# A change to a kernel

A Trainium2 kernel in Tile for eight cores. Each change is traced through the code before it is run; then its result is given, and at the end why.

## The inputs

From the reference program:

~~~python
kernel_name = 'mk_vit_tower_d1_tok_img512_r4_bfeb8d'
~~~

The reference program's inputs, by name, type and shape, before any split over the cores:

~~~text
x: bfloat16 [64, 1, 128, 128]
L0_tok_W1_w: bfloat16 [128, 256]
L0_tok_W1_b: bfloat16 [128]
L0_tok_W1_sw: bfloat16 [128, 256]
L0_tok_W1_sb: bfloat16 [128]
L0_tok_W2_w: bfloat16 [128, 256]
L0_tok_W2_b: bfloat16 [128]
L0_tok_W2_sw: bfloat16 [128, 256]
L0_tok_W2_sb: bfloat16 [128]
L0_tok_W3_w: bfloat16 [128, 128]
L0_tok_W3_b: bfloat16 [128]
L0_tok_eps_in1: bfloat16 [256]
L0_tok_eps_out1: bfloat16 [128]
L0_tok_eps_in2: bfloat16 [256]
L0_tok_eps_out2: bfloat16 [128]
L0_attn_W_qkv: bfloat16 [128, 256]
L0_attn_W_proj: bfloat16 [128, 128]
L0_attn_b_proj: bfloat16 [128]
L0_ffn_expert_sel: bfloat16 [32, 128]
L0_ffn_keys: bfloat16 [32, 128, 128]
L0_ffn_values: bfloat16 [32, 128, 128]
~~~

## The kernel

This version passes the check below.

~~~python
import math
import numpy as np
import concourse.bass as bass
from concourse import mybir
BF = mybir.dt.bfloat16
F32 = mybir.dt.float32
AF = mybir.ActivationFunctionType
ALU = mybir.AluOpType
AX = mybir.AxisListType
TABLES = ("center", "mean", "pos_n", "pe_c", "ind_b", "swap", "live", "blk", "pos_p0", "pos_p1", "pe")
def input_shard_spec():
    return {"x": (("core_a", "core_b", "hbm"), None, None, None)}
def _constants():
    import ml_dtypes
    L, EMB = 64, 128
    pos = np.arange(L, dtype=np.float32)[:, None]
    div = np.exp(np.arange(0, EMB, 2, dtype=np.float32) * np.float32(-math.log(10000.0) / EMB))
    ang = (pos * div).astype(np.float32)
    pe = np.stack([np.sin(ang), np.cos(ang)], axis=-1).reshape(L, EMB).astype(np.float32)
    def halves(a):
        hi = a.astype(ml_dtypes.bfloat16).astype(np.float32)
        return np.concatenate([hi, a - hi], axis=0)
    k = np.arange(128)
    row, col = k[:, None], k[None, :]
    same = (row // 32) == (col // 32)
    t = {}
    t["center"] = np.eye(128) - 1.0 / 128
    t["mean"] = np.full((128, 128), 1.0 / 128)
    t["pos_n"] = (row % 64) == (col % 64)
    t["pos_p0"], t["pos_p1"] = ((row % 64) == ((2 * col + i) % 64) for i in range(2))
    t["pe"] = halves(pe)
    t["pe_c"] = halves(pe - pe.mean(axis=1, keepdims=True))
    live = same & (row % 32 < 16)
    t["live"] = live
    t["ind_b"] = (live & (col % 32 == 17)) | ((row == col) & (row % 32 == 16))
    t["swap"] = 2.0 * ((row == col) & (row % 32 < 16)) - 1.0 * (same & (row % 32 == 17) & (col % 32 == 16)) \
        - 1.0 * (same & (row % 32 == 16) & (col % 32 == 17))
    t["blk"] = (row // 64) == (col % 32 // 16)
    bf = np.concatenate([np.asarray(t[n], np.float32) for n in TABLES], axis=1)
    f32c = np.concatenate([(row % 32 == 16), np.broadcast_to(128.0 * np.arange(1, 33), (128, 32)),
                           np.where(row < 32, 128.0 * (row + 1), -1.0)], axis=1).astype(np.float32)
    return f32c, bf.astype(ml_dtypes.bfloat16)
def kernel(tc, ins, outs):
    nc = tc.nc
    ins = {k: v[tuple(slice(None) for _ in v.shape)] for k, v in ins.items()}
    out = outs[0][tuple(slice(None) for _ in outs[0].shape)]
    f32c, bfc = _constants()
    f32_d = nc.inline_tensor(f32c, name="cf32")
    bf_d = nc.inline_tensor(bfc, name="cbf")
    NE, NS = 32, 12
    PSUM = bass.MemoryType.PSUM
    NoSync = mybir.DependencyInfo(mybir.DependencyClass.NoSync, mybir.DependencyReason.DATA)
    def after(later, earlier):
        tc.add_manual_dep(later.ins, earlier.ins.name, NoSync, reason="order")
    pe_last = []
    def mmul(**kw):
        pe_last[:] = [nc.tensor.matmul(**kw)]
        return pe_last[0]
    def transpose(**kw):
        pe_last[:] = [nc.tensor.transpose(**kw)]
        return pe_last[0]
    def warm(n, bank, rhs=None, cols=512):
        for _ in range(n):
            mm = nc.tensor.matmul(out=bank[:, 0:cols], lhsT=ones[:, 0:128], rhs=ones[:, 0:cols] if rhs is None else rhs, start=True, stop=True)
            if pe_last:
                after(mm, pe_last[0])
            pe_last[:] = [mm]
    with (
        tc.tile_pool(name="const", bufs=1) as cp,
        tc.tile_pool(name="act", bufs=1) as ap,
        tc.tile_pool(name="work", bufs=2) as wp,
    ):
        last = {}
        def load(eng, o, i):
            ins_ = eng.dma_start(out=o, in_=i)
            if id(eng) in last:
                after(ins_, last[id(eng)])
            last[id(eng)] = ins_
            return ins_
        SP, ACT, POOL = nc.sync, nc.scalar, nc.gpsimd
        cb = cp.tile([128, len(TABLES) * 128], BF, name="cb")
        T = {n: cb[:, i * 128:(i + 1) * 128] for i, n in enumerate(TABLES)}
        idt = cp.tile([128, 128], BF, name="idt")
        ident = idt[:]
        ones = cp.tile([128, 512], BF, name="ones")
        nc.vector.memset(ones[:], 1.0)
        nc.gpsimd.memset(ident, 0.0)
        xs = ap.tile([128, 8, 8, 16], BF, name="xs")
        eps = cp.tile([128, 6], BF, name="eps")
        bias = cp.tile([128, 6], BF, name="bias")
        brow = cp.tile([128, 128], BF, name="brow")
        wsb = cp.tile([128, 4, 256], BF, name="wsb")
        w3 = cp.tile([128, 128], BF, name="w3")
        wpn = cp.tile([128, 128], BF, name="wpn")
        wqkv = cp.tile([128, 256], BF, name="wqkv")
        sel = cp.tile([32, 128], BF, name="sel")
        cf = cp.tile([128, 34], F32, name="cf")
        keys = cp.tile([128, NE, 128], BF, name="keys")
        vals = cp.tile([128, NE, 128], BF, name="vals")
        load(SP, xs[:].rearrange("p a b c -> p (a b c)"), ins["x"].flatten().rearrange("(p f) -> p f", p=128))
        for i in range(2):
            load(SP, eps[:, 4 + i:5 + i], ins[f"L0_tok_eps_out{i + 1}"].unsqueeze(1))
            load(POOL, eps[:, 2 * i:2 * i + 2], ins[f"L0_tok_eps_in{i + 1}"].rearrange("(h p) -> p h", h=2))
        ident_ = nc.gpsimd.affine_select(out=ident, in_=ident, compare_op=ALU.not_equal, fill=1.0, base=0, pattern=[[-1, 128]],
                                         channel_multiplier=1)
        after(ident_, last[id(POOL)])
        last[id(POOL)] = ident_
        for j, n in enumerate(("L0_tok_W1_sw", "L0_tok_W2_sw", "L0_tok_W1_w", "L0_tok_W2_w")):
            load(SP, wsb[:, j, :], ins[n])
        for i, n in ((0, "L0_tok_W1_b"), (2, "L0_tok_W1_sb"), (4, "L0_tok_W3_b"), (5, "L0_attn_b_proj")):
            load(POOL, bias[:, i:i + 1], ins[n].unsqueeze(1))
        nc.gpsimd.memset(brow[:], 0.0)
        perm = cp.tile([128, 4, 2, 16], BF, name="perm")
        for g in range(2):
            nc.gpsimd.tensor_copy(out=perm[:, :, g, :], in_=ident[:, g * 64:(g + 1) * 64].rearrange("p (r d) -> p r d", r=4))
        load(SP, w3[:], ins["L0_tok_W3_w"])
        for i, n in ((1, "L0_tok_W2_b"), (3, "L0_tok_W2_sb")):
            load(SP, bias[:, i:i + 1], ins[n].unsqueeze(1))
        load(SP, cb[:, 0:512], bf_d[:, 0:512])
        load(SP, wqkv[:], ins["L0_attn_W_qkv"])
        load(SP, cf[:], f32_d[:, :])
        load(SP, wpn[:], ins["L0_attn_W_proj"])
        load(SP, sel[:], ins["L0_ffn_expert_sel"])
        load(SP, cb[:, 512:], bf_d[:, 512:])
        for i, n in enumerate(("L0_tok_W3_b", "L0_attn_b_proj")):
            load(POOL, brow[i:i + 1, :], ins[n].unsqueeze(0))
        for i in range(4):
            e = slice(8 * i, 8 * i + 8)
            load(SP, keys[:, e], ins["L0_ffn_keys"][e].rearrange("e d h -> d e h"))
        for i in range(4):
            e = slice(8 * i, 8 * i + 8)
            load(SP, vals[:, e], ins["L0_ffn_values"][e].rearrange("e h d -> h e d"))
        kf, vf = keys[:].rearrange("p e h -> p (e h)"), vals[:].rearrange("p e h -> p (e h)")
        col_b, code_row, code_col = cf[:, 0:1], cf[0:1, 1:33], cf[:, 33:34]
        nc.scalar.preload_act_table_set("sqrt_and_others")
        epsc = cp.tile([128, 2], F32, name="epsc")
        nc.vector.memset(epsc[:, 0:1], 1e-5)
        nc.vector.memset(epsc[:, 1:2], 1e-18)
        zT = ap.tile([128, 512], BF, name="zT")
        w3T = cp.tile([128, 128], BF, name="w3T")
        w3c = cp.tile([128, 128], BF, name="w3c")
        bc = cp.tile([128, 2], F32, name="bc")
        with tc.tile_pool(name="ps1", bufs=1, space=PSUM) as pp:
            psw = pp.tile([128, 2, 2, 128], BF, name="psw")
            pw = [pp.tile([128, 2, 128], BF, name=f"pw{i}") for i in range(2)]
            pgi = [[pp.tile([128, 256], F32, name="pgi00")], []]
            pts = [pp.tile([128, 4, 64, 2], BF, name=f"pxt{half}") for half in range(2)]
            pgi[0].append(pp.tile([128, 256], F32, name="pgi01"))
            bank = pp.tile([128, 512], F32, name="bank")
            warm(5, bank)
            ab = wp.tile([128, 6], F32, name="ab")
            sg = wp.tile([128, 6], F32, name="sg")
            fn = cp.tile([128, 6], F32, name="fn")
            xj = ap.tile([128, 8, 8, 16], BF, name="xj")
            xjs = [nc.vector.tensor_copy(out=xj[:, half * 4:half * 4 + 4],
                                         in_=xs[:, :, half * 4:half * 4 + 4, :].rearrange("p y j x -> p j y x")) for half in range(2)]
            def noise(c, prev=None):
                op_ = nc.vector.scalar_tensor_tensor(out=ab[:, c], in0=eps[:, c], scalar=-1.0, in1=eps[:, c], op0=ALU.mult, op1=ALU.max)
                if prev:
                    after(op_, prev)
                sg_ = nc.vector.tensor_scalar(out=sg[:, c], in0=eps[:, c], scalar1=0.0, scalar2=2.0, op0=ALU.is_ge, op1=ALU.mult)
                after(sg_, op_)
                root = nc.scalar.activation(out=ab[:, c], in_=ab[:, c], func=AF.Sqrt)
                f_ = nc.vector.scalar_tensor_tensor(out=fn[:, c], in0=sg[:, c], scalar=-1.0, in1=ab[:, c], op0=ALU.add, op1=ALU.mult)
                return root, sg_, f_
            _, sg_, _ = noise(slice(4, 6), xjs[0])
            after(xjs[1], sg_)
            swo = cp.tile([128, 2, 256], BF, name="swo")
            for i in range(2):
                prev = nc.vector.tensor_scalar(out=swo[:, i], in0=wsb[:, i], scalar1=fn[:, 4 + i:5 + i], scalar2=None, op0=ALU.mult)
            cps = []
            xT = ap.tile([128, 2, 64, 8], BF, name="xT")
            for half in range(2):
                pt = pts[half]
                for jj in range(4):
                    mmul(out=pt[:, jj].rearrange("p a b -> p (a b)"), lhsT=xj[:, half * 4 + jj].rearrange("p y x -> p (y x)"),
                         rhs=ident, is_transpose=True, start=True, stop=True)
                cps.append(nc.scalar.copy(
                    out=xT[:, :, :, half * 4:half * 4 + 4].rearrange("p h b j -> p j b h"), in_=pt[:]))
            for i in range(2):
                root, sg_, fin = noise(slice(2 * i, 2 * i + 2), prev)
                after(root, cps[i])
            tblm = nc.scalar.preload_act_table_set("mish")
            after(tblm, root)
            wT = cp.tile([128, 2, 2, 128], BF, name="wT")
            wn = cp.tile([128, 2, 2, 128], BF, name="wn")
            for i in range(2):
                for ph in range(2):
                    transpose(out=psw[:, i, ph, :], in_=swo[:, i, ph * 128:(ph + 1) * 128], identity=ident)
            for i in range(2):
                for ph in range(2):
                    transpose(out=pw[i][:, ph, :], in_=wsb[:, 2 + i, ph * 128:(ph + 1) * 128], identity=ident)
            warm(2, bank)
            bn = cp.tile([128, 2], F32, name="bn")
            prev = sg_
            for i in range(2):
                cp_ = nc.vector.tensor_copy(out=wT[:, i], in_=pw[i][:])
                after(cp_, prev)
                for ph in range(2):
                    wn_ = nc.vector.scalar_tensor_tensor(out=wn[:, i, ph], in0=psw[:, i, ph], scalar=fn[:, 2 * i + ph:2 * i + ph + 1],
                                                   in1=wT[:, i, ph], op0=ALU.mult, op1=ALU.add)
                prev = nc.vector.scalar_tensor_tensor(out=bn[:, i:i + 1], in0=bias[:, 2 + i:3 + i], scalar=fn[:, 4 + i:5 + i],
                                                      in1=bias[:, i:i + 1], op0=ALU.mult, op1=ALU.add)
                after(prev, wn_)
            mish = None
            pgi[1] = [pp.tile([128, 256], F32, name=f"pgi1{i}", tag=f"pxt{i}") for i in range(2)]
            p3 = pp.tile([128, 264], F32, name="p3", tag="pw1")
            for hf in range(2):
                cols = slice(hf * 256, hf * 256 + 256)
                for i in range(2):
                    for ph in range(2):
                        mmul(out=pgi[hf][i][:], lhsT=wn[:, i, ph, :], rhs=xT[:, ph, hf * 32:(hf + 1) * 32].rearrange("p b j -> p (b j)"),
                             start=(ph == 0), stop=(ph == 1))
                m = wp.tile([128, 256], F32, name="m")
                mish = nc.scalar.activation(out=m[:], in_=pgi[hf][0][:], func=AF.Mish, bias=bn[:, 0:1])
                z_ = nc.vector.scalar_tensor_tensor(out=zT[:, cols], in0=pgi[hf][1][:], scalar=bn[:, 1:2], in1=m[:], op0=ALU.add, op1=ALU.mult)
                if hf == 0:
                    mmul(out=p3[:, 128:256], lhsT=w3[:], rhs=T["center"], start=True, stop=True)
                    mmul(out=p3[:, 0:128], lhsT=w3[:], rhs=ident, start=True, stop=True)
                    mmul(out=p3[:, 256:258], lhsT=T["center"], rhs=bias[:, 4:6], start=True, stop=True)
                    after(nc.vector.tensor_copy(out=w3c[:], in_=p3[:, 128:256]), prev)
            nc.vector.tensor_copy(out=bc[:], in_=p3[:, 256:258])
            nc.vector.tensor_tensor(out=bc[:, 1:2], in0=bc[:, 0:1], in1=bc[:, 1:2], op=ALU.add)
            after(nc.vector.tensor_copy(out=w3T[:], in_=p3[:, 0:128]), z_)
            warm(3, bank)
        wq = cp.tile([128, 2, 4, 32], BF, name="wq")
        nc.gpsimd.memset(wq[:], 0.0)
        w4 = wqkv[:].rearrange("p (d c g r) -> p d c g r", d=16, c=2, g=2)
        for g in range(2):
            nc.gpsimd.tensor_copy(out=wq[:, g, :, 0:16].rearrange("p r d -> p d r"), in_=w4[:, :, 0, g, :])
        wv = cp.tile([128, 2, 4, 16], BF, name="wv")
        for g in range(2):
            nc.gpsimd.tensor_copy(out=wv[:, g].rearrange("p r d -> p d r"), in_=w4[:, :, 1, g, :])
        vbd = ap.tile([128, 8, 4, 2, 16], BF, name="vbd")
        nc.gpsimd.memset(vbd[:], 0.0)
        w = ap.tile([128, 4, 128], BF, name="w")
        nc.gpsimd.memset(w[:], 0.0)
        tbl1 = nc.scalar.preload_act_table_set("natural_log_exp_and_others")
        after(tbl1, mish)
        yT = ap.tile([128, 512], BF, name="yT")
        xnT = ap.tile([128, 512], BF, name="xnT")
        atT = ap.tile([128, 512], BF, name="atT")
        wTm = ap.tile([128, 512], BF, name="wTm")
        pick = ap.tile([128, 2, NE], BF, name="pick")
        code = ap.tile([1, 2, 2, NE], BF, name="code")
        top = ap.tile([1, 2, NE], BF, name="top")
        ids = ap.tile([1, 2, NE], mybir.dt.int32, name="ids")
        count = ap.tile([1, 2], F32, name="count")
        every = [ap.tile([128, 8, 258], BF, name=f"every{i}") for i in range(2)]
        mine = [ap.tile([128, 258], BF, name=f"mine{i}") for i in range(2)]
        for i in range(2):
            nc.gpsimd.memset(mine[i][:, 256:258], 0.0)
        wprT = cp.tile([128, 128], BF, name="wprT")
        wp2 = cp.tile([128, 2, 128], BF, name="wp2")
        wpc, wpr = wp2[:, 0], wp2[:, 1]
        selT = cp.tile([128, 32], BF, name="selT")
        ov = out.rearrange("b s d -> (b s) d").rearrange("(r h p t) d -> h p r (t d)", r=8, h=2, t=2)
        def layernorm(hc, bcol_, dst, tag):
            s = wp.tile([128, 256], BF, name=f"s{tag}")
            nc.scalar.activation(out=s[:], in_=hc[:, 0:256], func=AF.Square, bias=bcol_)
            mmul(out=hc[:, 256:512], lhsT=T["mean"], rhs=s[:], start=True, stop=True)
            rs = wp.tile([128, 256], F32, name=f"rs{tag}")
            ln = nc.scalar.activation(out=rs[:], in_=hc[:, 256:512], func=AF.Ln, bias=epsc[:, 0:1])
            after(ln, tbl1)
            nc.scalar.activation(out=rs[:], in_=rs[:], func=AF.Exp, scale=-0.5)
            nc.vector.scalar_tensor_tensor(out=dst, in0=hc[:, 0:256], scalar=bcol_, in1=rs[:], op0=ALU.add, op1=ALU.mult)
            return hc[:, 256:512]
        def prepare():
            p4 = qp.tile([128, 160], F32, name="p4", tag="q")
            mmul(out=p4[:, 0:128], lhsT=wpn[:], rhs=perm[:].rearrange("p r g d -> p (r g d)"), start=True, stop=True)
            mmul(out=p4[:, 128:160], lhsT=sel[:], rhs=ident[0:32, 0:32], start=True, stop=True)
            nc.vector.tensor_copy(out=wprT[:], in_=p4[:, 0:128])
            nc.vector.tensor_copy(out=selT[:], in_=p4[:, 128:160])
            p5 = qp.tile([128, 2, 128], F32, name="p5", tag="q")
            mmul(out=p5[:, 0], lhsT=wprT[:], rhs=T["center"], start=True, stop=True)
            mmul(out=p5[:, 1], lhsT=wprT[:], rhs=ident, start=True, stop=True)
            nc.vector.tensor_copy(out=wp2[:], in_=p5[:])
        first, late, sent, spare = [], [], [], []
        order = {}
        def half(hf):
            cols = slice(hf * 256, hf * 256 + 256)
            pos2 = T["pos_n"].unsqueeze(1).to_broadcast([128, 2, 128])
            p1 = qp.tile([128, 512], F32, name="p1", tag="q")
            mmul(out=p1[:, 0:256], lhsT=T["pe_c"], rhs=pos2, start=True, stop=False)
            mmul(out=p1[:, 0:256], lhsT=w3c[:], rhs=zT[:, cols], start=False, stop=True)
            yield
            xh = xnT[:, cols]
            var = layernorm(p1, bc[:, 0:1], xh, "a")
            yield
            vm = wp.tile([128, 4], F32, name="vm")
            nc.vector.tensor_reduce(out=vm[:], in_=var.rearrange("p (b t) -> p b t", b=4), axis=AX.X, op=ALU.max)
            bm2 = wp.tile([128, 4], F32, name="bm2")
            nc.vector.tensor_scalar(out=bm2[:], in0=vm[:], scalar1=1e-5, scalar2=None, op0=ALU.add)
            nc.vector.reciprocal(out=bm2[:], in_=bm2[:])
            nc.vector.scalar_tensor_tensor(out=bm2[:], in0=vm[:], scalar=128.0, in1=bm2[:], op0=ALU.mult, op1=ALU.mult)
            pq = qp.tile([128, 2, 256], F32, name="pq", tag="q")
            for g in range(2):
                mmul(out=pq[:, g], lhsT=wq[:, g].rearrange("p r d -> p (r d)"), rhs=xh, start=(g == 0), stop=False,
                                 skip_group_check=True)
            sq = wp.tile([128, 2, 256], BF, name="sq")
            nc.scalar.activation(out=sq[:], in_=pq[:], func=AF.Square, bias=col_b)
            yield
            pv = qp.tile([128, 512], F32, name="pv", tag="q")
            s8 = sq[:].rearrange("p g (b u t) -> p (g b) u t", b=4, u=8)
            for u in range(8):
                mmul(out=pv[:, 256:320].rearrange("p (a t) -> p a t", a=8), lhsT=T["live"], rhs=s8[:, :, u, :],
                                 start=(u == 0), stop=(u == 7))
            for g in range(2):
                mmul(out=pq[:, g], lhsT=T["ind_b"], rhs=sq[:, g], start=False, stop=True, skip_group_check=True)
            red = wp.tile([128, 8], F32, name="red")
            nc.vector.tensor_reduce(out=red[:], in_=pv[:, 256:320].rearrange("p (a t) -> p a t", a=8), axis=AX.X, op=ALU.add)
            B = wp.tile([128, 2, 256], BF, name="B")
            b_ = nc.scalar.copy(out=B[:], in_=pq[:])
            if hf == 1:
                order["B"] = b_
            yield
            c = wp.tile([128, 2, 4], F32, name="c")
            nc.vector.tensor_tensor(out=c[:], in0=red[:].rearrange("p (g b) -> p g b", g=2),
                                    in1=bm2[:].unsqueeze(1).to_broadcast([128, 2, 4]), op=ALU.mult)
            nc.scalar.activation(out=c[:], in_=c[:], func=AF.Ln, bias=epsc[:, 1:2])
            c_ = nc.scalar.activation(out=c[:], in_=c[:], func=AF.Exp, scale=0.5)
            if hf == 0:
                after(order["B"], c_)
            pA = qp.tile([128, 512], F32, name="pA", tag="q")
            mmul(out=pA[:], lhsT=T["swap"], rhs=B[:].rearrange("p g t -> p (g t)"), start=True, stop=True)
            yield
            for b in range(4):
                for g in range(2):
                    mmul(out=pv[g * 64:(g + 1) * 64, b * 64:(b + 1) * 64],
                                     lhsT=xnT[:, (4 * hf + b) * 64:(4 * hf + b + 1) * 64],
                                     rhs=wv[:, g].rearrange("p r d -> p (r d)"), start=True, stop=True)
            pvv = pv[:, 0:256].rearrange("p (b r d) -> p b r d", b=4, r=4)
            nc.vector.tensor_scalar(out=c[:], in0=c[:], scalar1=1e-10, scalar2=0.01, op0=ALU.add, op1=ALU.mult)
            nc.vector.reciprocal(out=c[:], in_=c[:])
            A = wp.tile([128, 2, 256], BF, name="A")
            A_ = nc.vector.tensor_tensor(out=A[:].rearrange("p g (b t) -> p (g b) t", b=4), in0=pA[:].rearrange("p (a t) -> p a t", t=64),
                                    in1=c[:].rearrange("p g b -> p (g b)").unsqueeze(2).to_broadcast([128, 8, 64]), op=ALU.mult)
            order["A"] = A_
            yield
            for g in range(2):
                h = slice(64 * g, 64 * g + 64)
                after(nc.vector.tensor_copy(out=vbd[h, 4 * hf:4 * hf + 4, :, g, :], in_=pvv[h]), order["A"])
            eS = wp.tile([128, 4, 4, 64], BF, name="eS")
            pn = qp.tile([128, 2, 256], F32, name="pn", tag="q")
            spare[:] = [pn[:].rearrange("p a t -> p (a t)")]
            for rr in range(2):
                S = S2[hf][:, :, 0:256]
                for r2 in range(2):
                    r = 2 * rr + r2
                    for b in range(4):
                        for g in range(2):
                            mmul(out=S[g * 64:(g + 1) * 64, r2, b * 64:(b + 1) * 64], lhsT=A[r * 32:(r + 1) * 32, g, b * 64:(b + 1) * 64],
                                             rhs=B[r * 32:(r + 1) * 32, g, b * 64:(b + 1) * 64], start=True, stop=True,
                                             tile_position=(r * 32, g * 64))
                nc.scalar.activation(out=eS[:, 2 * rr:2 * rr + 2].rearrange("p r b t -> p r (b t)"), in_=S, func=AF.Exp)
                yield
                for r in range(2 * rr, 2 * rr + 2):
                    mmul(out=pn[r * 32:(r + 1) * 32, 1], lhsT=T["blk"][:, 0:32], rhs=eS[:, r].rearrange("p b t -> p (b t)"),
                                     start=True, stop=True, tile_position=(0, r * 32))
            for r in range(4):
                for b in range(4):
                    mmul(out=pn[r * 32:(r + 1) * 32, 0, b * 64:(b + 1) * 64], lhsT=vbd[:, 4 * hf + b, r].rearrange("p g d -> p (g d)"),
                                     rhs=eS[:, r, b, :], start=True, stop=True, tile_position=(0, r * 32))
            rd = wp.tile([128, 256], F32, name="rd")
            nc.scalar.activation(out=rd[:], in_=pn[:, 1], func=AF.Ln)
            nc.scalar.activation(out=rd[:], in_=rd[:], func=AF.Exp, scale=-1.0)
            yield
            nc.vector.tensor_tensor(out=atT[:, cols], in0=pn[:, 0], in1=rd[:], op=ALU.mult)
            yield
            p2 = qp.tile([128, 512], F32, name="p2", tag="q")
            mmul(out=p2[:, 0:256], lhsT=T["pe_c"], rhs=pos2, start=True, stop=False)
            mmul(out=p2[:, 0:256], lhsT=w3c[:], rhs=zT[:, cols], start=False, stop=False)
            mmul(out=p2[:, 0:256], lhsT=wpc, rhs=atT[:, cols], start=False, stop=True)
            yield
            yh = yT[:, cols]
            layernorm(p2, bc[:, 1:2], yh, "b")
            yield
            for t in range(2):
                tk = bass.ds(hf * 256 + t, 128, step=2)
                acc = pout[:, 2 * hf + t, :]
                for i, (l, r) in enumerate(((T[f"pos_p{t}"], T["pe"]), (ones[:, 0:128], brow[:]), (zT[:, tk], w3T[:]), (atT[:, tk], wpr))):
                    prev = pe_last[0]
                    mm = mmul(out=acc, lhsT=l, rhs=r, start=not first, stop=False, skip_group_check=True)
                    after(mm, prev)
                    if first:
                        after(mm, first[0])
                    else:
                        first.append(mm)
            yield
            pl, pm = (qp.tile([128, 2, 32], F32, name=n, tag="q") for n in ("pl", "pm"))
            for t in range(2):
                for o in (pl, pm):
                    mmul(out=o[:, t, :], lhsT=yT[:, (2 * hf + t) * 128:(2 * hf + t + 1) * 128], rhs=selT[:], start=True, stop=True)
            m8 = wp.tile([128, 2, 8], F32, name="m8")
            ge = wp.tile([128, 2, 32], BF, name="ge")
            for t in range(2):
                x_ = nc.vector.max(out=m8[:, t, :], in_=pl[:, t, :])
                if hf == 1:
                    after(x_, order["ge"])
            ge_ = nc.vector.tensor_tensor(out=ge[:], in0=pl[:], in1=m8[:, :, 1:2].to_broadcast([128, 2, 32]), op=ALU.is_ge)
            if hf == 0:
                order["ge"] = ge_
            else:
                after(ge_, order["ids"])
            ex = wp.tile([128, 2, 32], F32, name="ex")
            nc.scalar.activation(out=ex[:], in_=pm[:], func=AF.Exp, scale=-1.0)
            nc.vector.tensor_scalar(out=ex[:], in0=ex[:], scalar1=1e18, scalar2=1.0, op0=ALU.min, op1=ALU.add)
            nc.scalar.activation(out=ex[:], in_=ex[:], func=AF.Ln)
            nc.scalar.activation(out=ex[:], in_=ex[:], func=AF.Exp, scale=-1.0)
            yield
            pk = qp.tile([128, 512], F32, name="pk", tag="q")
            for t in range(2):
                mmul(out=pk[0:1, 0:NE], lhsT=ones[:, 0:1], rhs=ge[:, t], start=(t == 0), stop=(t == 1))
            nc.vector.scalar_tensor_tensor(out=code[:, hf, 0], in0=pk[0:1, 0:NE], scalar=0.0, in1=code_row, op0=ALU.is_gt, op1=ALU.mult)
            yield
            def weigh(prev):
                w_ = nc.vector.tensor_tensor(out=w[:, 2 * hf:2 * hf + 2, 0:NE], in0=ge[:], in1=ex[:], op=ALU.mult)
                after(w_, prev)
                if hf == 0:
                    order["ids"] = prev
                    order["w"] = w_
            ranked(hf, 0, weigh)
            yield
            pwt = qp.tile([128, 256], BF, name="pwt", tag="q")
            for t in range(2):
                transpose(out=pwt[:, t * 128:(t + 1) * 128], in_=w[:, 2 * hf + t], identity=ident)
            nc.scalar.copy(out=wTm[:, cols], in_=pwt[:])
            picked(hf, 0)
            yield
            some = wp.tile([1, NE], F32, name="some")
            nc.vector.tensor_scalar(out=some[:], in0=code[:, hf, 0], scalar1=1.0, scalar2=None, op0=ALU.min)
            nc.vector.tensor_reduce(out=count[:, hf:hf + 1], in_=some[:], axis=AX.X, op=ALU.add)
            if hf == 1:
                nc.vector.tensor_tensor(out=mine[1][0:1, 256:257], in0=count[:, 0:1], in1=count[:, 1:2], op=ALU.max)
            yield
        def ranked(hf, k, meanwhile=None):
            for i in (2 * k, 2 * k + 1):
                src, dst = (code[:, hf, j % 2] for j in (i, i + 1))
                if i == 2:
                    nc.vector.match_replace(out=src, in_to_replace=top[:, hf, 8:16], in_values=dst, imm_value=0.0)
                m = top[:, hf, 8 * i:8 * i + 8]
                nc.vector.max(out=m, in_=src)
                i_ = nc.vector.tensor_scalar(out=ids[:, hf, 8 * i:8 * i + 8], in0=m, scalar1=-128.0, scalar2=0.0, op0=ALU.add, op1=ALU.max)
                if i == 0 and meanwhile:
                    meanwhile(i_)
                if i % 2 == 0:
                    nc.vector.match_replace(out=dst, in_to_replace=m, in_values=src, imm_value=0.0)
        def picked(hf, k):
            r = slice(16 * k, 16 * k + 16)
            pb = qp.tile([128, 16], F32, name="pb", tag="q")
            mmul(out=pb[:], lhsT=ones[0:1, 0:128], rhs=top[:, hf, r], start=True, stop=True)
            nc.vector.tensor_scalar(out=pick[:, hf, r], in0=pb[:], scalar1=code_col, scalar2=None, op0=ALU.is_equal)
        def experts(hf, lo, hi, late):
            cols = slice(hf * 256, hf * 256 + 256)
            for e in range(lo, hi, 2):
                if (e - lo) % 4 == 0:
                    n = min(4, hi - e)
                    _, regs = nc.values_load_multi_w_load_instructions(
                        ids[0:1, hf, e:e + n], engines=[mybir.EngineType.PE], min_val=0, max_val=128 * (NE - 1),
                        skip_runtime_bounds_check_because="each is 128 times an expert number in use, or 0")
                ofs = regs[(e - lo) % 4:(e - lo) % 4 + 2]
                ph_ = qp.tile([128, 2, 256], F32, name="ph_", tag="q")
                for i in range(2):
                    mmul(out=ph_[:, i], lhsT=kf[:, bass.ds(ofs[i], 128)], rhs=yT[:, cols], start=True, stop=True)
                rl = wp.tile([128, 2, 256], BF, name="rl", bufs=3)
                nc.scalar.activation(out=rl[:], in_=ph_[:], func=AF.Relu)
                pwb = qp.tile([128, 2, 256], F32, name="pwb", tag="q")
                for i in range(2):
                    mm = mmul(out=pwb[:, i], lhsT=pick[:, hf, e + i:e + i + 1].to_broadcast([128, 128]), rhs=wTm[:, cols],
                              start=True, stop=True)
                hw = wp.tile([128, 2, 256], BF, name="hw", bufs=4)
                nc.vector.tensor_tensor(out=hw[:], in0=pwb[:], in1=rl[:], op=ALU.mult)
                late.append((hf, ofs, hw))
                if len(late) > 2:
                    values(late.pop(0), mm)
                yield
        def values(job, mm=None):
            hf, ofs, hw = job
            for i in range(2):
                for t in range(2):
                    m = mmul(out=pout[:, 2 * hf + t, :], lhsT=hw[:, i, bass.ds(t, 128, step=2)], rhs=vf[:, bass.ds(ofs[i], 128)],
                             start=False, stop=True, skip_group_check=True)
                    if mm is not None:
                        after(m, mm)
        with tc.tile_pool(name="ps2", bufs=4, space=PSUM, reuse_waits="tile") as qp, \
                tc.tile_pool(name="ps2s", bufs=1, space=PSUM, reuse_waits="tile") as sp:
            S2 = [sp.tile([128, 2, 512], F32, name=f"S{i}") for i in range(2)]
            pout = S2[1][:, 0].rearrange("p (t d) -> p t d", t=4)
            bank = S2[1][:, 1]
            gens = [half(0), half(1)]
            WARM = [2, 3, 1, 1, 2, 1, 2, 1, 1, 2, 2, 0, 1]
            def copy_out(i):
                nc.scalar.copy(out=mine[i][:, 0:256], in_=pout[:, 2 * i:2 * i + 2, :].rearrange("p t d -> p (t d)"))
            def send(cc, i):
                cc.remote_dma_broadcast_einops(every[i][:], mine[i][:], remote_sem=cc.sems[i], repeat="R p f -> S p R f")
                cc.wait_inc(cc.sems[i], 16, acquire=[every[i][:]])
                nc.sync.dma_start(out=ov[i], in_=every[i][:, :, 0:256])
            shared = [every[0][:], every[1][:]]
            with tc.collective(replica_groups=[list(range(8))], shared_outs=shared, sems=2) as cc:
                for n, k in enumerate(WARM):
                    if n == 1:
                        prepare()
                    for g in gens:
                        next(g)
                    if n in (6, 7):
                        warm(k, spare[0], cols=256)
                    else:
                        warm(k, bank)
                next(gens[0])
                warm(2, bank, cols=256)
                warm(1, bank, kf[:, bass.ds(0, 256, step=16)], cols=256)
                next(gens[0])
                warm(1, bank, vf[:, bass.ds(0, 256, step=16)], cols=256)
                next(gens[0])
                warm(1, bank, cols=256)
                next(gens[1])
                next(gens[0])
                warm(1, bank, cols=256)
                between = [1, 1, 1, 0, 1]
                for i in range(2):
                    for _ in experts(i, 0, NS, late):
                        if between:
                            next(gens[between.pop(0)], None)
                        if late[0][0] == 1 and i == 1 and not sent:
                            sent.append(1)
                            copy_out(0)
                            send(cc, 0)
                for job in late:
                    values(job)
                copy_out(1)
                send(cc, 1)
            most = ap.tile([1, 1], mybir.dt.int32, name="most")
            nc.vector.tensor_reduce(out=most[:], in_=every[1][0:1, :, 256:257].rearrange("p r o -> p o r"), axis=AX.X, op=ALU.max)
            over = nc.values_load(most[0:1, 0:1], min_val=0, max_val=NE, skip_runtime_bounds_check_because="a count of at most 32 experts")
            with tc.If(over > NS, preferred_fallthrough_block=False):
                more = []
                for i in range(2):
                    ranked(i, 1)
                    picked(i, 1)
                    for _ in experts(i, NS, NE, more):
                        pass
                for job in more:
                    values(job)
                with tc.collective(replica_groups=[list(range(8))], shared_outs=shared, sems=2) as cc:
                    for i in range(2):
                        copy_out(i)
                        send(cc, i)
~~~

## The check

Each version is built for the chip and then run in the instruction-level simulator with its race detector on. The run must end, and the outputs must be finite and agree with the reference within bounds. A version can fail by a data race, a semaphore race, a deadlock, NaN or inf, wrong values, a read of memory that it has not written, or a refusal by the build. The simulator fills memory that was never written with NaN and refuses most reads of bytes that still belong to an earlier tile. Tile gives a tile its slot at its first write; tiles of one tag take their slots in the order in which the code first writes them, while other ready work may be reordered; a deadlock over slots is found when the kernel is built. The race detector takes semaphore waits and drains, with what follows from them, as order. Queue order serves between TensorE's matmuls and transposes, except in the row-tile case below; on another engine it does not order a compute instruction's write after an earlier compute instruction's read, whatever the distance. It also counts as data races, when nothing orders them, two engines on one PSUM bank and 32-partition quadrant, reads included; two matmuls from different row tiles of one tiling mode into one bank and quadrant; and two Pool instructions in which different Q7 cores both read or both write the same 16 partitions, the cores being counted from each operand's start partition. A wait on an engine's compute instruction covers its earlier compute instructions. Most reads of SBUF or PSUM bytes last written under another tensor's name are refused, padding included.

## Change 1, to the kernel above

~~~diff
--- before.py
+++ after.py
@@ -38,7 +38,7 @@
     t["blk"] = (row // 64) == (col % 32 // 16)
     bf = np.concatenate([np.asarray(t[n], np.float32) for n in TABLES], axis=1)
     f32c = np.concatenate([(row % 32 == 16), np.broadcast_to(128.0 * np.arange(1, 33), (128, 32)),
-                           np.where(row < 32, 128.0 * (row + 1), -1.0)], axis=1).astype(np.float32)
+                           128.0 * (row % 32 + 1)], axis=1).astype(np.float32)
     return f32c, bf.astype(ml_dtypes.bfloat16)
 def kernel(tc, ins, outs):
     nc = tc.nc
@@ -233,8 +233,7 @@
             nc.gpsimd.tensor_copy(out=wv[:, g].rearrange("p r d -> p d r"), in_=w4[:, :, 1, g, :])
         vbd = ap.tile([128, 8, 4, 2, 16], BF, name="vbd")
         nc.gpsimd.memset(vbd[:], 0.0)
-        w = ap.tile([128, 4, 128], BF, name="w")
-        nc.gpsimd.memset(w[:], 0.0)
+        w = ap.tile([128, 4, NE], BF, name="w")
         tbl1 = nc.scalar.preload_act_table_set("natural_log_exp_and_others")
         after(tbl1, mish)
         yT = ap.tile([128, 512], BF, name="yT")
@@ -414,16 +413,18 @@
             nc.vector.scalar_tensor_tensor(out=code[:, hf, 0], in0=pk[0:1, 0:NE], scalar=0.0, in1=code_row, op0=ALU.is_gt, op1=ALU.mult)
             yield
             def weigh(prev):
-                w_ = nc.vector.tensor_tensor(out=w[:, 2 * hf:2 * hf + 2, 0:NE], in0=ge[:], in1=ex[:], op=ALU.mult)
+                w_ = nc.vector.tensor_tensor(out=w[:, 2 * hf:2 * hf + 2], in0=ge[:], in1=ex[:], op=ALU.mult)
                 after(w_, prev)
                 if hf == 0:
                     order["ids"] = prev
                     order["w"] = w_
             ranked(hf, 0, weigh)
             yield
-            pwt = qp.tile([128, 256], BF, name="pwt", tag="q")
+            pwt = qp.tile([128, 256], F32, name="pwt", tag="q")
             for t in range(2):
-                transpose(out=pwt[:, t * 128:(t + 1) * 128], in_=w[:, 2 * hf + t], identity=ident)
+                for r in range(4):
+                    mmul(out=pwt[r * 32:(r + 1) * 32, t * 128:(t + 1) * 128], lhsT=w[:, 2 * hf + t], rhs=ident, start=True, stop=True,
+                         tile_position=(0, r * 32))
             nc.scalar.copy(out=wTm[:, cols], in_=pwt[:])
             picked(hf, 0)
             yield
@@ -452,28 +453,36 @@
             nc.vector.tensor_scalar(out=pick[:, hf, r], in0=pb[:], scalar1=code_col, scalar2=None, op0=ALU.is_equal)
         def experts(hf, lo, hi, late):
             cols = slice(hf * 256, hf * 256 + 256)
-            for e in range(lo, hi, 2):
-                if (e - lo) % 4 == 0:
-                    n = min(4, hi - e)
-                    _, regs = nc.values_load_multi_w_load_instructions(
-                        ids[0:1, hf, e:e + n], engines=[mybir.EngineType.PE], min_val=0, max_val=128 * (NE - 1),
-                        skip_runtime_bounds_check_because="each is 128 times an expert number in use, or 0")
-                ofs = regs[(e - lo) % 4:(e - lo) % 4 + 2]
-                ph_ = qp.tile([128, 2, 256], F32, name="ph_", tag="q")
+            for e in range(lo, hi, 4):
+                _, regs = nc.values_load_multi_w_load_instructions(
+                    ids[0:1, hf, e:e + 4], engines=[mybir.EngineType.PE], min_val=0, max_val=128 * (NE - 1),
+                    skip_runtime_bounds_check_because="each is 128 times the number of an expert in use, or 0")
+                rls = []
+                for p in range(2):
+                    ph_ = qp.tile([128, 2, 256], F32, name="ph_", tag="q")
+                    for i in range(2):
+                        mmul(out=ph_[:, i], lhsT=kf[:, bass.ds(regs[2 * p + i], 128)], rhs=yT[:, cols], start=True, stop=True)
+                    rl = wp.tile([128, 2, 256], BF, name="rl", bufs=4)
+                    nc.scalar.activation(out=rl[:], in_=ph_[:], func=AF.Relu)
+                    rls.append(rl)
+                if e % 8 == 0:
+                    pwb = [S2[0][:, p].rearrange("p (i t) -> p i t", i=2) for p in range(2)]
+                else:
+                    pwb = [qp.tile([128, 2, 256], F32, name="pwb", tag="q")[:] for p in range(2)]
                 for i in range(2):
-                    mmul(out=ph_[:, i], lhsT=kf[:, bass.ds(ofs[i], 128)], rhs=yT[:, cols], start=True, stop=True)
-                rl = wp.tile([128, 2, 256], BF, name="rl", bufs=3)
-                nc.scalar.activation(out=rl[:], in_=ph_[:], func=AF.Relu)
-                pwb = qp.tile([128, 2, 256], F32, name="pwb", tag="q")
-                for i in range(2):
-                    mm = mmul(out=pwb[:, i], lhsT=pick[:, hf, e + i:e + i + 1].to_broadcast([128, 128]), rhs=wTm[:, cols],
-                              start=True, stop=True)
-                hw = wp.tile([128, 2, 256], BF, name="hw", bufs=4)
-                nc.vector.tensor_tensor(out=hw[:], in0=pwb[:], in1=rl[:], op=ALU.mult)
-                late.append((hf, ofs, hw))
-                if len(late) > 2:
+                    for p in range(2):
+                        r = slice(32 * (2 * i + p), 32 * (2 * i + p) + 32)
+                        mm = mmul(out=pwb[p][:, i], lhsT=pick[r, hf, e + 2 * p + i:e + 2 * p + i + 1].to_broadcast([32, 128]),
+                                  rhs=wTm[r, cols], start=True, stop=True, tile_position=(r.start, 0))
+                for p in range(2):
+                    hw = wp.tile([128, 2, 256], BF, name="hw", bufs=6)
+                    nc.vector.tensor_tensor(out=hw[:], in0=pwb[p], in1=rls[p][:], op=ALU.mult)
+                    late.append((hf, regs[2 * p:2 * p + 2], hw))
+                while len(late) > 2:
                     values(late.pop(0), mm)
-                yield
+                    yield
+                if e == lo:
+                    yield
         def values(job, mm=None):
             hf, ofs, hw = job
             for i in range(2):
@@ -516,7 +525,8 @@
                 next(gens[1])
                 next(gens[0])
                 warm(1, bank, cols=256)
-                between = [1, 1, 1, 0, 1]
+                next(gens[1])
+                between = [1, 1, 0, 1]
                 for i in range(2):
                     for _ in experts(i, 0, NS, late):
                         if between:
~~~

### Trace

1. The hunks, in the diff's order.
 - `_constants`: the third `f32c` block (read as `cf` column 33, `code_col`) becomes `128.0 * (row % 32 + 1)` in place of a value with -1 below row 32.
 - `w` shrinks to [128, 4, 32] and loses its Pool memset.
 - `weigh` writes all of `w[:, 2*hf:2*hf+2]`.
 - `pwt` becomes F32 [128, 256], one "q" slot, filled by eight matmuls at `tile_position=(0, r * 32)` in place of two transposes.
 - `experts` handles four experts per trip: two `ph_` tiles, two `rl` (bufs 4), two `pwb` banks (in `S2[0]` or tag "q"), four matmuls of 32 rows each, two `hw` (bufs 6), and new yields.
 - The schedule gains one `next(gens[1])`, and `between` loses a 1.

2. Constant block. `row` is [128, 1], so `128.0 * (row % 32 + 1)` is [128, 1]. Concatenated with [128, 1] and [128, 32] it gives 34 columns, as `cf` has. Partition 32q + n then holds 128(n+1), the code of expert n in each quadrant. `picked` compares with this on all 128 partitions, so `pick` is a one-hot repeated in four quadrants. Each 32-row slice is a complete selector.

3. `w`. Are any bytes of it read unwritten? For hf=0 `weigh` writes `w[:, 0:2]`, for hf=1 `w[:, 2:4]`, all 32 columns. The readers are `lhsT=w[:, 2 * hf + t]`, [128, 32], called after `ranked(hf, 0, weigh)`. The dropped memset had covered only columns 32 to 127, which no longer exist.

4. `pwt`. Each matmul computes `w.T @ ident`, [32, 128], into partitions 32r to 32r+31 and columns 128t to 128t+127. Over r=0..3 and t=0..1 all 128 x 256 elements are written before `nc.scalar.copy(out=wTm[:, cols], in_=pwt[:])`. F32 256 columns take 1 KiB, one bank. All have row tile 0 and K=128; the four column tiles write separate quadrants. The two t values of one r share a quadrant, but also the same tile, and each uses `start=True` on disjoint columns without accumulating afterwards. This closes, and every quadrant of `wTm` holds the same 32 rows.

5. Schedule. `half` reaches yield 13 in the `WARM` loop. Then gens[0] goes to 14, 15, 16, gens[1] to 14, gens[0] to 17, and the new call takes gens[1] to 15. `between = [1, 1, 0, 1]` takes gens[1] to 16 and 17, gens[0] to 18, gens[1] to 18.
 Yields of `experts(0, 0, 12)`: at e=0 `late` is 2, so the `while` does nothing and `if e == lo` yields once. At e=4 `late` is 4, giving two pops and two yields. At e=8 two more. That is five yields for four entries, so half 1 is finished, with `ids`, `pick` and `wTm` written, before `experts(1, ...)`. The `count` max comes at gens[1] 18, after gens[0] 18.

6. `copy_out(0)`. At i=1, e=0, `late` holds two jobs of half 0 and two of half 1. The first pop leaves `late[0][0] == 0`; the second leaves 1, and only then is `copy_out(0)` called, after the last half-0 `values`. No half-0 sum is missed.

7. Loop bounds: `range(0, 12, 4)` is 0, 4, 8 and `range(12, 32, 4)` is 12, 16, 20, 24, 28. `pick` index e+2p+i reaches at most 31. The pairing is consistent: `pwb[p][:, i]` is expert e+2p+i, as are `regs[2 * p + i]` and `hw[:, i]`.

8. Slots and storage. "q" has four slots, written in the order ph_, ph_, pwb, pwb. Each `ph_` is freed by its Relu, which needs only an `rl`; four `rl` hold two trips, and six `hw` hold at most four jobs in `late` plus some in flight. No cycle appears. For e = 0, 8, 16, 24 `pwb` is `S2[0][:, p]`: tile [128, 2, 512] F32, one bank per p. Its earlier use is half 0's scores, read by the Exp; the dependency is tracked under the same tile. `pout` and `bank` are in `S2[1]`, so untouched.

9. The four selector matmuls. Operands start at partitions 0, 32, 64, 96 with K=32, matching `tile_position=(r.start, 0)`, and both operands use the same rows `r`. With r = 32(2i + p), in issue order:
 - i=0, p=0: row tile 0, bank of `pwb[0]`, columns 0-255.
 - i=0, p=1: row tile 32, bank of `pwb[1]`, columns 0-255.
 - i=1, p=0: row tile 64, bank of `pwb[0]`, columns 256-511.
 - i=1, p=1: row tile 96, bank of `pwb[1]`, columns 256-511.
 M is 128, so every one writes all four quadrants of its bank.

10. Do the first and third conflict? They come from different row tiles, 0 and 64, of one tiling mode, into one bank and the same quadrants. Disjoint columns do not help: the Trainium skill's PSUM page says that different row tiles cannot access the same bank at the same time, that software must synchronise them, and that such writes raise the collision error. Queue order does not serve across row tiles.

11. Is there anything that orders them? Between them stands only the p=1 matmul of row tile 32, also on TensorE and without any wait on the first matmul. A slot wait that it might carry is for the previous users of that slot, read by other engines. The first reader of `pwb[0]` is the `hw` multiply, after both. Tile gives two TensorE writes of one tile queue order only. By contrast the scores `S` put r=0 and r=1 in separate banks, and r=2 returns to bank 0 only after the Exp has read it. Here the interleaving by p only alternates banks; the pair returns to each bank with no read between.

12. The same holds for row tiles 32 and 96 in `pwb[1]`, and for every trip, e=0 of half 0 being the first. Both storage choices have it, since a "q" `pwb` of [128, 2, 256] F32 is 2048 bytes, one bank.

13. Weighing: values, slots, initialisation and schedule close. The unordered writes of two row tiles into one bank occur on every schedule in the first `experts` trip. The expected outcome is a data race reported as a PSUM bank conflict.

Verdict before the run: it fails with a data race (chance of passing: 5 in 100).

### Result

The version failed with a data race.

~~~text
concourse.bass_interp.WorkerRaceCondition: Worker process crashed during simulation: 1 (exit code 1), 2 (exit code 1), 3 (exit code 1), 4 (exit code 1), 5 (exit code 1), 6 (exit code 1), 7 (exit code 1), 8 (exit code 1)
Worker 1 raised bass_rust.PsumBankConflict: PSUM bank conflict (core 0): PE WRITE(S0_300) and the earlier PE WRITE(S0_300) both use PSUM bank 4, partitions 0-31, and nothing orders them: the earlier instruction is PE instruction #536 and engine PE is only synchronized with PE instructions through #520. PSUM collision: two Tensor Engine matmuls from different row tiles (stationary operands at SBUF partitions 0 and 64, tiling mode 32x128) write the same PSUM bank quadrant (partitions 0-127 and 0-127) without ordering. The PE array runs different row tiles of one tiling mode concurrently; on trn2 [cut]
Prior Instruction I-687 :  PE Matmult wait:S[Activation_88]>=42 out=[dt.float32@S0_300_set:[[1024, 128], [1, 256]]] in=[dt.bfloat16@wTm_279_set:[[512, 32], [1, 256]], dt.bfloat16@pick_280_set:[[64, 32], [0, 128]]] start_tensor_calc=True stop_tensor_calc=True tile_size=(32, 128) tile_position=(0, 0) ldweights=False  layer=timed_kernel
Current Instruction I-689 :  PE Matmult out=[dt.float32@S0_300_set+256:[[1024, 128], [1, 256]]] in=[dt.bfloat16@wTm_279_set+32768:[[512, 32], [1, 256]], dt.bfloat16@pick_280_set+4097:[[64, 32], [0, 128]]] start_tensor_calc=True stop_tensor_calc=True tile_size=(32, 128) tile_position=(64, 0) ldweights=False  layer=timed_kernel
Prior Instruction Traceback:
File "kernel.py", line 531, in kernel
for _ in experts(i, 0, NS, late):
File "kernel.py", line 475, in experts
mm = mmul(out=pwb[p][:, i], lhsT=pick[r, hf, e + 2 * p + i:e + 2 * p + i + 1].to_broadcast([32, 128]),
File "kernel.py", line 57, in mmul
pe_last[:] = [nc.tensor.matmul(
~~~

## Trying a fix

Step 10 found this fault. Its first and third matmuls are I-687 at tile_position=(0, 0) and I-689 at (64, 0), both into bank 4 of S0_300. Step 12 covers (32, 0) and (96, 0). Each bank needs a single row tile, so r must depend on p alone.

~~~diff
--- before.py
+++ after.py
@@ -472,5 +472,5 @@
                 for i in range(2):
                     for p in range(2):
-                        r = slice(32 * (2 * i + p), 32 * (2 * i + p) + 32)
+                        r = slice(32 * p, 32 * p + 32)
                         mm = mmul(out=pwb[p][:, i], lhsT=pick[r, hf, e + 2 * p + i:e + 2 * p + i + 1].to_broadcast([32, 128]),
                                   rhs=wTm[r, cols], start=True, stop=True, tile_position=(r.start, 0))
~~~

Both column halves of `pwb[0]` now come from row tile 0 and both of `pwb[1]` from row tile 32, so queue order serves within each bank while the two tiles may still overlap. All quadrants of `pick` and `wTm` hold the same rows, so values stay. No slot or byte count changes. A bank's next trip waits for the `hw` read. The main risk is a later fault that the crash in the first trip hid. Chance of passing: 87 in 100.

The patched version passed the check.

The run confirms that one row tile per bank cures the fault; it was not run on a chip. In the try's cause, "r must depend on p alone" is too strong: a wait between the two row tiles, or a bank for each, would also serve. The patch gives up half of the row packing, two row tiles for four. Quadrants 2 and 3 of `pick` and `wTm` are still filled, but no selector matmul reads them.

## Why change 1 failed

The rule is in the Trainium skill's PSUM page: different row tiles may not write one bank and quadrant at the same time, and software must synchronize them. Tile adds only queue order between two TensorE writes of one tile. Before the change each selector matmul had K=128 and row tile 0, so queue order was enough. The hazard is real on a chip: for such writes that page reports error 1004, measured at four or more fp32 columns per matmul, and these have 256.

The trace in hindsight. The verdict before the run was right. Steps 9 to 11 decided it: the four row tiles listed per bank, then the absence of any wait between the first and third matmul. Step 3 is false in "had covered only columns 32 to 127": the dropped memset wrote all of `w[:]`, and only columns 32 to 127 depended on it, so the conclusion of the step holds. The "-1 below row 32" of step 1 is true only if read as rows 32 and up. Step 4 holds: with K=128 its row tile is 0 throughout. The patched version differs from the failing one in one line, so its pass supports the slots, schedule, `w`, `pwt` and constants of steps 2 to 8 in the simulator, though its selector matmuls read only quadrants 0 and 1 of `pick` and `wTm`.

To carry over. When matmuls are placed on row tiles of the array, list row tile against PSUM bank and quadrant for each matmul: two row tiles of one tiling mode may write a bank's quadrant only with a wait or an explicit drain between them, even on disjoint columns.
